# A change to a kernel

A Trainium2 kernel in raw Bass. Each change is traced through the code before it is run; then its result is given, and at the end why.

## The inputs

The reference program's inputs, by name, type and shape:

~~~text
L0_attn_x: float32 [4, 512, 128]
L0_attn_w_qkv: float32 [384, 128]
L0_attn_b_qkv: float32 [384]
L0_attn_w_out: float32 [128, 128]
L0_attn_b_out: float32 [128]
L0_ffn_Wg: float32 [128, 8]
L0_ffn_W1: float32 [8, 128, 256]
L0_ffn_b1: float32 [8, 256]
L0_ffn_W2: float32 [8, 256, 128]
L0_ffn_b2: float32 [8, 128]
L0_c: float32 [4, 128]
L0_wmod: float32 [128, 768]
L1_attn_Wq: float32 [128, 128]
L1_attn_Wk: float32 [128, 128]
L1_attn_Wv: float32 [128, 128]
L1_attn_Wo: float32 [128, 128]
L1_attn_bo: float32 [128]
L1_attn_betas: float32 [1, 4, 1, 1]
L1_attn_mem: float32 [4, 32, 32]
L1_attn_z: float32 [4, 32, 1]
L1_ffn_Wqkv: float32 [6, 128, 3072]
L1_ffn_q_scale: float32 [6, 64]
L1_ffn_k_scale: float32 [6, 64]
L1_ffn_Wo: float32 [6, 1024, 128]
L1_ffn_ln_g: float32 [6, 128]
L1_ffn_ln_b: float32 [6, 128]
L1_ffn_W1: float32 [6, 128, 682]
L1_ffn_b1: float32 [6, 682]
L1_ffn_W2: float32 [6, 341, 128]
L1_ffn_b2: float32 [6, 128]
L1_c: float32 [4, 128]
L1_wmod: float32 [128, 768]
~~~

## The kernel

This version passes the check below. Parts that the changes do not touch are left out, as marked.

~~~python
import math
from contextlib import ExitStack
import numpy as np
import concourse.bass as bass
from concourse import mybir
F32 = mybir.dt.float32
F32R = mybir.dt.float32r
BF16 = mybir.dt.bfloat16
ALU = mybir.AluOpType
ACT = mybir.ActivationFunctionType
AX = mybir.AxisListType
P = 128
B = 4
S = 512
T = S // P
# ... lines 16 to 20 left out
DEPTH, HL, DL, WIN = 6, 16, 64, 32
# ... lines 22 to 64 left out
    def __init__(self, eng, sem, base=0):
        self.eng, self.sem, self.base, self.n = eng, sem, base, 0
# ... lines 67 to 80 left out
def build(nc, ins, out):
    ctx = ExitStack()
    with ctx:
        def sb(name, shape, dt=F32):
            return ctx.enter_context(nc.sbuf_tensor(name, shape, dt))
        def here():
            return (nc.sbuf_base + 31) // 32 * 32
        def sem(name):
            return ctx.enter_context(nc.semaphore(name))
# ... lines 90 to 133 left out
        YT = sb("YT", [P, B * S])
# ... lines 135 to 155 left out
        class Area:
            def __init__(self):
                self.at = 0
            def take(self, *shape, part=P):
                n = int(np.prod(shape))
                v = arena[0:part, self.at:self.at + n]
# ... lines 162 to 212 left out
        def H(b):
            return YT[:, b * S:(b + 1) * S]
        def rows(b):
            return YT[:, b * S:(b + 1) * S].rearrange("p (t k) -> p t k", k=P)
        a = Area()
        xsF, hB = xcur[:, 0, :], hT[:, 0, :]
# ... lines 219 to 232 left out
        ri = a.take(HL)
        PT = a.take(PAIRS, P)
        oT = a.take(PAIRS, 2 * P)
        ge = a.take(FFC, S)
        w1_hi = nc.alloc_sbuf_tensor_at("w1_hi", [P, 2 * DI], F32R, offset=arena_at + 4 * a.at)
        a.take(2 * DI)
        fa = a.take(FFC, S)
        oT_last = Vt[:, 0:2, :].rearrange("p t n -> p (t n)").rearrange("p (a q) -> p a q", q=2 * P)
        V2 = slab[:, 0:G * INNER].rearrange("p (b w f) -> p b w f", b=2, w=G)
        On = slab[:, G * INNER:(G + 1) * INNER]
        fin = rb.rearrange("p k n -> p (k n)").rearrange("p (b s) -> p b s", b=B)
        fout = ra.rearrange("p r k n -> p (r k n)")[:, 0:B * S].rearrange("p (b s) -> p b s", b=B)
        pj = ctx.enter_context(nc.psum_tensor("pj", [P, 2, S], F32))
        tr = ctx.enter_context(nc.psum_tensor("tr", [P, 2, S], F32))
        sc = ctx.enter_context(nc.psum_tensor("sc", [P, 2, S], F32))
        oo = ctx.enter_context(nc.psum_tensor("oo", [P, 2, S], F32))
        STACK = [pj[:, 0], pj[:, 1], tr[:, 0], tr[:, 1]]
        SBANK = [pj[:, 0], pj[:, 1], sc[:, 0]]
        TBANK = [tr[:, 0], tr[:, 1], sc[:, 1]]
        AUX = oo[:, 1]
        ld_const = sem("ld_const")
        ld_late = sem("ld_late")
        ld_x = [sem(f"ld_x{b}") for b in range(B)]
        ld_mid = sem("ld_mid")
        ld_q, ld_k, ld_v, ld_wo, ld_ff = sem("ld_q"), sem("ld_k"), sem("ld_v"), sem("ld_wo"), sem("ld_ff")
        st_out = sem("st_out")
        dve_c, pool_c = sem("dve_c"), sem("pool_c")
        zeroed = sem("zeroed")
        set_tr = sem("set_tr")
        set_ev = sem("set_ev")
        silu_e, silu_d = sem("silu_e"), sem("silu_d")
        x_tr, x_in = sem("x_tr"), sem("x_in")
        mod_ok = sem("mod_ok")
        ln_in, ln_var, ln_rstd, ln_norm, ln_back, ln_out = (
            sem("ln_in"), sem("ln_var"), sem("ln_rstd"), sem("ln_norm"), sem("ln_back"), sem("ln_out"))
        qk_mm, qk_ev, v_mm, v_ev = sem("qk_mm"), sem("qk_ev"), sem("v_mm"), sem("v_ev")
        q_masked = sem("q_masked")
        st_mm, st_hi, st_lo = sem("st_mm"), sem("st_hi"), sem("st_lo")
        scores, biased, probs, p_tr, pe_dve, pe_act, pv_done = (
            sem("scores"), sem("biased"), sem("probs"), sem("p_tr"), sem("pe_dve"), sem("pe_act"),
            sem("pv_done"))
        o_copied, o_tr, o_tok = sem("o_copied"), sem("o_tr"), sem("o_tok")
        of_tr, of_ev, prj, x_add = sem("of_tr"), sem("of_ev"), sem("prj"), sem("x_add")
        elu_m, elu_e, elu_s, mem_mm, mixed = (
            sem("elu_m"), sem("elu_e"), sem("elu_s"), sem("mem_mm"), sem("mixed"))
        am_ok = sem("am_ok")
        lg_mm, lg_sub, lg_exp, routed, s_tr, s_ev = (
            sem("lg_mm"), sem("lg_sub"), sem("lg_exp"), sem("routed"), sem("s_tr"), sem("s_ev"))
        m_h, m_relu, m_bc, m_sc, m_y = (
            sem("m_h"), sem("m_relu"), sem("m_bc"), sem("m_sc"), sem("m_y"))
        gate_out = sem("gate_out")
        gate_in = [sem(f"gate_in{n}") for n in range(NE)]
        y_in = sem("y_in")
        xs_h, xs_m, xs_l, tabs = sem("xs_h"), sem("xs_m"), sem("xs_l"), sem("tabs")
        wh_ok, wl_ok = (sem("wq_h"), sem("wk_h"), sem("wv_h")), (sem("wq_l"), sem("wk_l"), sem("wv_l"))
        pj_mm, sq_ev, rot_ev, ss_ok, qk_rdy, v_cp = (
            sem("pj_mm"), sem("sq_ev"), sem("rot_ev"), sem("ss_ok"), sem("qk_rdy"), sem("v_cp"))
        qk_tr, qk_cp, sc_mm, t_sub, e_exp, ri_ok = (
            sem("qk_tr"), sem("qk_cp"), sem("sc_mm"), sem("t_sub"), sem("e_exp"), sem("ri_ok"))
        e_tr, on_ok, on_tr = sem("e_tr"), sem("on_ok"), sem("on_tr")
        v2_in = (sem("v2_even"), sem("v2_odd"))
        pt_cp, o_mm, o_cp, wo_mm, y_att, xs_f = (
            sem("pt_cp"), sem("o_mm"), sem("o_cp"), sem("wo_mm"), sem("y_att"), sem("xs_f"))
        up_cp, ge_early, ff_early = sem("up_cp"), sem("ge_early"), sem("ff_early")
        ld_w1, w1_h, w1_l, hb_h, hb_l = sem("ld_w1"), sem("w1_h"), sem("w1_l"), sem("hb_h"), sem("hb_l")
        w1_mm, gelu_ev, ff_ev, w2_mm, y_ff = (
            sem("w1_mm"), sem("gelu_ev"), sem("ff_ev"), sem("w2_mm"), sem("y_ff"))
        lnb_in, lnb_var, lnb_rstd, lnb_norm, lnb_back, lnb_out = (
            sem("lnb_in"), sem("lnb_var"), sem("lnb_rstd"), sem("lnb_norm"), sem("lnb_back"), sem("lnb_out"))
        masked, tab_ok = sem("masked"), sem("tab_ok")
        x_fin, f_tr, f_cp = sem("x_fin"), sem("f_tr"), sem("f_cp")
        ln_bn, ln_ag, lnb_bn, lnb_ag = sem("ln_bn"), sem("ln_ag"), sem("lnb_bn"), sem("lnb_ag")
        mx_ok, sm_ok, r_ok, sum_ok = sem("mx_ok"), sem("sm_ok"), sem("r_ok"), sem("sum_ok")
        pow_ok, log_ok, newt = sem("pow_ok"), sem("log_ok"), sem("newt")
        LNA = (ln_in, ln_var, ln_rstd, ln_norm, ln_back, ln_out, ln_bn, ln_ag)
        LNB = (lnb_in, lnb_var, lnb_rstd, lnb_norm, lnb_back, lnb_out, lnb_bn, lnb_ag)
        NORMS = [("A", 0), ("A", 1), ("A", 2), ("B", 0), ("A", 3), ("B", 1), ("B", 2), ("B", 3),
                 ("C", 0), ("C", 1), ("C", 2), ("C", 3), ("D", 0), ("D", 1), ("D", 2), ("D", 3)]
        NORM_AT = {n_: i for i, n_ in enumerate(NORMS)}
        ENTERED = {n_: i for i, n_ in enumerate(n_ for n_ in NORMS if n_[0] != "A")}
        NORM_BANKS = {n_: (sc[:, 1], oo[:, 1]) for n_ in NORMS}
        for b_ in range(B):
            NORM_BANKS["A", b_] = (None, AUX)
            NORM_BANKS["D", b_] = (oo[:, 0], oo[:, 1])
        for b_ in range(B - 1):
            NORM_BANKS["B", b_] = (AUX, AUX)
        NORM_BANKS["D", 0] = (AUX, AUX)
        NORM_BANKS["C", 3] = (oo[:, 0], oo[:, 1])
        LN_COLS = {"A": (CA, SA), "B": (CB, SB), "C": (6 + CA, 6 + SA), "D": (6 + CB, 6 + SB)}
        LD_W = (ld_q, ld_k, ld_v)
        LNB_BANKS = (sc[:, 1], oo[:, 0])
        def wait(eng, s_, v_):
            if v_ > 0:
                eng.wait_ge(s_, v_)
        block = ctx.enter_context(nc.Block())
        N_CONST = []
        NB = DEPTH * B
        NTILE = NB * T
        def LC(m, k, w=P):
            return lcol[0:w, m // B, k:k + 1]
        class Slot:
            def __init__(self, l, b, t):
                self.l, self.b, self.t = l, b, t
                self.n = l * B + b
                self.g = self.n * T + t
                first, last = l == 0, l == DEPTH
                self.later = 0 < l < DEPTH
                self.new = not last
                self.c_ = t < 1 and b == 0 if last else not (first and b == 0 and t < 1)
                self.d_ = t < 2 and b == 0 if last else not (first and b == 0 and t < 2)
                self.m1 = None if (first and b < 1) or (last and b > 0) else self.n - 1
                self.m2 = None if first and b < 2 else self.n - 2
                self.l1 = l if b >= 1 else l - 1
                self.l2 = l if b >= 2 else l - 1
                self.mw, self.iw = (self.n, 0) if t == 3 else (self.m1, t + 1)
                self.lw = l if t == 3 or b >= 1 else l - 1
                self.yw = (b if t == 3 else (b - 1) % B) * S + self.iw * P
                self.y0, self.y1, self.y2 = ((b - k) % B * S for k in range(3))
                self.ahead = None if last or (b == B - 1 and l == DEPTH - 1) else (b + 1) % B * S
        def run_slots(slot):
            for l in range(DEPTH):
                for b in range(B):
                    for t in range(T):
                        slot(Slot(l, b, t))
        TA, TZ, MY, MZ = NTILE - 2, NTILE - 1, NB - 2, NB - 1
        def gated(m, k):
            return m + 1 if m < MY else MY + (m - MY) * FFC + k + 1
        LAST_FF = {MY: (pj, sc, pj), MZ: (pj, sc, tr)}
        LAST_DOWN = {MY: oo[:, 1], MZ: oo[:, 0]}
        LAST_NORM = (tr[:, 0], tr[:, 1])
        LAST_TURN = (oo[:, 0], oo[:, 1], oo[:, 1], pj[:, 0])
        @block.sync
        def _(sp):
# ... lines 366 to 421 left out
            def wo_weights(l):
                wait(sp, wo_mm, l * (T * B))
# ... lines 424 to 448 left out
            def slot(s_):
# ... lines 450 to 452 left out
                layer_end = s_.ahead is not None and b == B - 1 and t == T - 1
# ... lines 454 to 500 left out
        def _(pe):
# ... lines 502 to 545 left out
            def stack_banks(k, b, lo, hi):
                for i in range(lo, hi):
# ... lines 548 to 572 left out
            def group_out(k, g):
                gb = places(k)[3]
                pe.wait_ge(o_copied, gb + g + 1)
                for t in range(T):
                    last = tp(oo[:, 0, t * P:(t + 1) * P], OTs[:, t * P:(t + 1) * P])
# ... lines 578 to 588 left out
            def weigh(k, g, i, lo, hi):
                nh = places(k)[0]
                for j in range(lo, hi):
                    for r in range(4):
                        h, q = 4 * g + r, slice(32 * r, 32 * r + 32)
                        last = mm(oo[q, 0, i * P:(i + 1) * P], VH[(h // nh + k) % 2][:, j, h % nh, :],
# ... lines 595 to 640 left out
            def first_layer(h):
# ... lines 642 to 644 left out
                if b < B - 1:
# ... lines 646 to 657 left out
                    for f, i in enumerate(FILL.get(r, ())):
# ... lines 659 to 662 left out
                        stack(0, b + 1, i, oo[:, 0] if f else AUX)
                    if r == 12:
                        pe.wait_ge(o_tok, h // 4 - 1)
                        value_rows(0, b + 1, oo[:, 0])
# ... lines 667 to 704 left out
            def down(j):
                b, n = divmod(j, NE)
                if n == 0:
# ... lines 708 to 712 left out
                    mm(oo[:, 0], mb2[:, :], sT[0:NE, :], stop=False)
                pe.wait_ge(m_sc, j + 1)
                for c in range(2):
                    last = mm(oo[:, 0], mw2[:, n, c, :], hsc[:, j % 2, c, :], start=False,
                              stop=(n == NE - 1 and c == 1))
                last.then_inc(m_y, 1)
            def beside(b, n):
# ... lines 720 to 735 left out
                if b >= 2:
# ... lines 737 to 739 left out
                    if n == 3:
                        memory(b - 2, (sc[:, 1], oo[:, 1]))
# ... lines 742 to 773 left out
            def second_layer():
# ... lines 775 to 797 left out
                out_turn(1, 1, oo[:, 0])
# ... lines 799 to 802 left out
                out_project(1, 1, oo[:, 0])
# ... lines 804 to 827 left out
                for u in range(2):
                    mm(sc[:, u], ident[:, :], YT[:, 0:S])
# ... lines 830 to 902 left out
            def values(n, g, t, i):
# ... lines 904 to 907 left out
                for pr in range(4 * i, 4 * i + 4):
                    for u in range(2):
                        d = slice(u * DL, (u + 1) * DL)
                        for w in range(G):
                            q = slice(w * WIN, (w + 1) * WIN)
                            last = mm(oo[q, u, pr * DL:(pr + 1) * DL], PT[d, pr, q],
# ... lines 914 to 925 left out
            def slot(s_):
                l, b, t, n, g = s_.l, s_.b, s_.t, s_.n, s_.g
                new, c_, d_, m1, m2 = s_.new, s_.c_, s_.d_, s_.m1, s_.m2
# ... lines 929 to 938 left out
                        pe.wait_ge(qk_cp, g * 4)
                    turn_both(g, t, 0)
                def turn_k():
                    if d_:
                        pe.wait_ge(pt_cp, (g - 1) * 2)
                    else:
                        pe.wait_ge(qk_cp, (g - 1) * 4 + 2)
                    turn_both(g - 1, t - 1, 1)
                def probs():
                    pe.wait_ge(e_exp, g - 1)
                    for j in range(2):
                        if c_:
                            pe.wait_ge(qk_cp, (g - 1) * 4 + j + 1)
                        else:
                            pe.wait_ge(o_cp, (g - 3) * 2 + j + 1)
                        turn_probs(g - 2, j)
                def values_(i):
                    if i == 0 and s_.mw is not None:
                        pe.wait_ge(y_att, s_.mw * T + s_.iw + 1)
                    if i == 0 and t == 0 and m2 is not None:
                        pe.wait_ge(lnb_out, m2 + 1)
                    if i == 0 and 1 <= t < 3 and m2 is not None:
                        pe.wait_ge(up_cp, m2 * 4 + 2 * t)
                    if i == 0 and t == 3 and m2 is not None:
                        pe.wait_ge(ff_ev, gated(m2, 2))
                    values(n2, g - 2, t2, i)
                def out_():
                    if c_:
                        pe.wait_ge(qk_cp, g * 4)
                    else:
                        pe.wait_ge(pt_cp, (g - 1) * 2)
                    turn_out(g - 2)
                def wo_quarter(m, i):
                    pe.wait_ge(o_cp, (m * T + i + 1) * 2)
                    tok, held = slice(i * P, (i + 1) * P), slice(i % 2 * P, (i % 2 + 1) * P)
                    for p_ in range(PAIRS):
                        last = mm(oo[:, 1, tok], wo[:, p_, :], oT[:, p_, held], start=(p_ == 0),
                                  stop=(p_ == PAIRS - 1))
                    last.then_inc(wo_mm, 1)
                def ff_down(m):
                    pe.wait_ge(ff_ev, gated(m, 2))
                    pe.wait_ge(ff_early, m + 1)
                    if b == 2:
                        pe.wait_ge(ld_ff, s_.l2 * 48 + 48)
                    pe.wait_ge(t_sub, g - 1)
                    for k, (o, w) in enumerate(CH):
                        last = mm(sc[:, 0], w2[0:w, k, :], fa[0:w, k, :], start=(k == 0), stop=(k == FFC - 1))
                    last.then_inc(w2_mm, 1)
                if b == 0 and t == 0:
                    pe.wait_ge(wl_ok[0], l + 1)
                queries(0)
                if s_.mw is not None:
                    if b == 0 and t == 3:
                        pe.wait_ge(ld_wo, l * 16 + 16)
                    if 1 <= t < 3 and m2 is not None:
                        pe.wait_ge(up_cp, m2 * 4 + 2 * t - 1)
                    if t == 3 and m2 is not None:
                        pe.wait_ge(gelu_ev, gated(m2, 2))
                    wait(pe, on_ok, g * 2 - 4)
                    wo_quarter(s_.mw, s_.iw)
                if t == 3 and m1 is not None:
                    pe.wait_ge(t_sub, g - 1)
                    pe.wait_ge(xs_f, m1 + 1)
                    norm_in(LNB, LNB_BANKS[0], xsF)
                queries(1)
                if g > 0:
                    crossing(g, 1)
                if g == 1:
                    turn_both(0, 0, 0)
                if t == 3 and m2 is not None:
                    ff_down(m2)
                if d_:
                    probs()
                if b == 0 and t == 0:
                    pe.wait_ge(wl_ok[1], l + 1)
                project(g, t, 2)
                if g == 0:
                    crossing(g, 1)
                if g == 2:
                    pe.wait_ge(y_in, B + 1)
                if d_:
                    values_(0)
                project(g, t, 3)
                crossing(g, 2)
                if c_:
                    turn_k()
                if d_:
                    values_(1)
                if b == 0 and t == 0:
                    pe.wait_ge(wl_ok[2], l + 1)
                project(g, t, 4)
                if g == 1:
                    pe.wait_ge(zeroed, 10)
                if c_:
                    window_scores(g - 1, (t - 1) % T, 0)
                if d_:
                    out_()
                if t < 3 and m2 is not None:
                    if b == 2 and t == 0:
                        pe.wait_ge(w1_l, s_.l2 + 1)
                    if t == 0:
                        pe.wait_ge(hb_h, m2 + 1)
                    pe.wait_ge(on_ok, g * 2 - 2)
                    ff_up(m2, t, oo)
                if t == 3 and m1 is not None:
                    pe.wait_ge(on_ok, g * 2 - 2)
                    norm_back(LNB, LNB_BANKS[1], m1)
                if c_:
                    window_scores(g - 1, (t - 1) % T, 1)
                if c_:
                    turn_q()
                project(g, t, 5)
            def final(b):
                pe.wait_ge(x_fin, b + 1)
                for t in range(T):
                    last = tp(LAST_TURN[b][:, t * P:(t + 1) * P], fin[:, b, t * P:(t + 1) * P])
                last.then_inc(f_tr, 1)
            def last_out_project(lo, hi):
                tok = slice(lo * P, hi * P)
                for p_ in range(PAIRS):
                    held = oT[:, p_, P:2 * P] if lo == 1 else oT_last[:, p_, :]
                    last = mm(oo[:, 0 if lo == 1 else 1, tok], wo[:, p_, :], held, start=(p_ == 0),
                              stop=(p_ == PAIRS - 1))
                last.then_inc(wo_mm, 1)
            def last_down(m):
                for k, (o, w) in enumerate(CH):
                    pe.wait_ge(ff_ev, gated(m, k))
                    last = mm(LAST_DOWN[m], w2[0:w, k, :], fa[0:w, k, :], start=(k == 0), stop=(k == FFC - 1))
                last.then_inc(w2_mm, 1)
            def drain():
                pe.wait_ge(v_cp, TZ * 2 + 2)
                pe.wait_ge(hb_h, MY + 1)
                ff_up(MY, 0, LAST_FF[MY][0])
                pe.wait_ge(e_exp, TA + 1)
                for j in range(2):
                    pe.wait_ge(qk_cp, TZ * 4 + j + 1)
                    turn_probs(TA, j)
                values(NB - 1, TA, T - 2, 0)
                pe.wait_ge(pt_cp, TA * 2 + 2)
                turn_both(TZ, T - 1, 1)
                values(NB - 1, TA, T - 2, 1)
                window_scores(TZ, T - 1, 0)
                window_scores(TZ, T - 1, 1)
                pe.wait_ge(qk_cp, TZ * 4 + 4)
                turn_out(TA)
                final(0)
                final(1)
                pe.wait_ge(e_exp, TZ + 1)
                for j in range(2):
                    pe.wait_ge(o_cp, TA * 2 + j + 1)
                    turn_probs(TZ, j)
                pe.wait_ge(f_cp, 2)
                values(NB - 1, TZ, T - 1, 0)
                values(NB - 1, TZ, T - 1, 1)
                pe.wait_ge(t_sub, TZ + 1)
                ff_up(MY, 1, LAST_FF[MY][1])
                pe.wait_ge(pt_cp, TZ * 2 + 2)
                turn_out(TZ)
                last_out_project(1, 2)
                pe.wait_ge(o_cp, NTILE * 2)
                last_out_project(2, 4)
                pe.wait_ge(ff_ev, gated(MY, 0))
                ff_up(MY, 2, LAST_FF[MY][2])
                pe.wait_ge(xs_f, MZ + 1)
                norm_in(LNB, LAST_NORM[0], xsF)
                last_down(MY)
                norm_back(LNB, LAST_NORM[1], MZ)
                pe.wait_ge(hb_h, MZ + 1)
                for k in range(FFC):
                    ff_up(MZ, k, LAST_FF[MZ][k])
                final(2)
                last_down(MZ)
                final(B - 1)
            run_slots(slot)
            drain()
        @block.vector
        def _(ve):
            v = nc.vector
            def ln_stats(sems, bank, k, entered):
                if entered is not None:
                    ve.wait_ge(sems[0], entered + 1)
                for t in range(T):
                    last = v.bn_stats(stats[:, t, :], bank[:, t * P:(t + 1) * P])
                last.then_inc(sems[6], 1)
                ve.wait_ge(sems[6], k + 1)
                for t in range(T):
                    last = v.bn_aggr(mv[:, t, :], stats[:, t, :])
                last.then_inc(sems[7], 1)
            def ln_apply(sems, bank, k):
                ve.wait_ge(sems[2], k + 1)
                for t in range(T):
                    last = v.tensor_scalar(xn[:, t, :], bank[:, t * P:(t + 1) * P], mv[:, t, 0:1],
                                           rstd[:, t:t + 1], ALU.subtract, ALU.mult)
                last.then_inc(sems[3], 1)
            def ln_first(m, b):
                if m == "A":
                    ve.wait_ge(ld_x[b], 16)
                    ln_stats(LNA, H(b), NORM_AT[m, b], None)
                else:
                    ln_stats(LNA, NORM_BANKS[m, b][0], NORM_AT[m, b], ENTERED[m, b])
            def ln_second(m, b):
                k = NORM_AT[m, b]
                if k >= 1:
                    ve.wait_ge(ln_back, k)
                ln_apply(LNA, H(b) if m == "A" else NORM_BANKS[m, b][0], k)
            ch = Chain(ve, dve_c)
            for u_ in range(2):
                v.memset(VH[u_][:, :, 0:H0, D0 + 1:PADH], 0.0)
                v.memset(VH[u_][:, :, 0:H0, D0:D0 + 1], 1.0)
            v.memset(wst[:, :, :, :, 3 * GW:P], 0.0)
            ln_first("A", 0)
            ve.wait_ge(silu_e, 2)
            ch.do(v.tensor_scalar(cw[:, 1], cw[:, 0], 1.0, None, ALU.add))
            ch.do(v.reciprocal(cw[:, 0], cw[:, 1]))
            v.tensor_tensor(cw[:, 2], cw[:, 0], cT[:, :, :], ALU.mult).then_inc(silu_d, 1)
            ch.do(v.tensor_scalar(beta[:, 2, :], beta[:, 1, :], 1.0, None, ALU.add))
            ch.do(v.reciprocal(beta[:, 1, :], beta[:, 2, :]))
            ch.do(v.tensor_scalar(beta[:, 2, :], beta[:, 1, :], -1.0, 1.0, ALU.mult, ALU.add))
            for g in range(2):
                ve.wait_ge(set_tr, g + 1)
                v.tensor_copy(wT[:, 4 * g:4 * g + 4, :], tr[:, g].rearrange("p (a b) -> p a b", b=P)
                              ).then_inc(set_ev, 1)
            ve.wait_ge(set_ev, 2)
            for k in range(2):
                for j in range(2):
                    for c in range(3):
                        v.tensor_scalar(wst[:, k, j, :, c * GW:(c + 1) * GW],
# ... lines 1166 to 1176 left out
            for j in (CA, CB, 6 + CA, 6 + CB):
                v.tensor_scalar(modT[:, :, j], modT[:, :, j], 1.0, None, ALU.add)
# ... lines 1179 to 1187 left out
            for j in (GA, GB, 6 + GA, 6 + GB):
                ins_ = v.scalar_tensor_tensor(out=modT[:, :, j], in0=gsgn[:, :, j], scalar=-1.0,
                                              in1=modT[:, :, j], op0=ALU.add, op1=ALU.mult)
            ch.do(ins_)
            ve.sem_inc(mod_ok, 1)
            def low(k, b, i, bank):
# ... lines 1194 to 1197 left out
                v.scalar_tensor_tensor(out=dst, in0=bank[q], scalar=bst[q, k, j, g_:g_ + 1],
                                       in1=dst, op0=ALU.add, op1=ALU.subtract).then_inc(st_lo, 1)
            def value_rows(k, b, bank):
# ... lines 1201 to 1204 left out
                if k == 0:
                    for t in range(T):
                        ins_ = v.tensor_tensor(dst[:, t, :, 0:d], src[:, t],
                                               bv[:, :].rearrange("p (h d) -> p h d", d=d), ALU.add)
# ... lines 1209 to 1211 left out
            def stack_banks(k, b, lo, hi):
                for i in range(lo, hi):
# ... lines 1214 to 1217 left out
            def elu_sum(b):
                ve.wait_ge(elu_e, b + 1)
                v.scalar_tensor_tensor(out=sqT, in0=qTs, scalar=0.0, in1=eq_, op0=ALU.max,
                                       op1=ALU.add).then_inc(elu_s, 1)
            def memory(b, banks):
                ve.wait_ge(mem_mm, b + 1)
                for t in range(T):
                    z = (t % 2) * (P + H1) + P
                    ins_ = v.tensor_scalar(den[:, t, :], banks[t // 2][:, z:z + H1], 1e-6, None, ALU.add)
# ... lines 1227 to 1237 left out
            def mix(b):
# ... lines 1239 to 1245 left out
                v.tensor_tensor(o_, o_, AM(b), ALU.add).then_inc(mixed, 1)
            def add_out(k, b, bank):
                ve.wait_ge(prj, k * B + b + 1)
                g_ = 6 * k + GA
                ch.do(v.tensor_scalar(tmp[:, :], bank, bout[:, k:k + 1], modT[:, b, g_:g_ + 1],
                                      ALU.add, ALU.mult))
                v.tensor_tensor(X(b), X(b), tmp[:, :], ALU.add).then_inc(x_add, 1)
            def group_out(k, g):
# ... lines 1254 to 1259 left out
                i_ = oo[:, 0].rearrange("p (t h d) -> p t h d", t=T, d=PADH)
# ... lines 1261 to 1268 left out
            def heads(k, h0, h1, first, each):
                nh, hb, sbs, gb = places(k)
                bias = (alibi, causal)[k]
                for h in range(h0, h1 + 1):
                    first(h)
                    for i in range(T):
                        if h < h1:
# ... lines 1276 to 1280 left out
                            v.tensor_tensor_reduce(out=Ssb[:, n % 4, 0:w], in0=SBANK[n % 3][:, 0:w],
                                                   in1=bias[:, S - w:S], scale=-1.0, scalar=3e38,
                                                   op0=ALU.add, op1=ALU.min,
# ... lines 1284 to 1304 left out
            def first_layer(h):
# ... lines 1306 to 1308 left out
                if b < B - 1:
# ... lines 1310 to 1312 left out
                    for f, i in enumerate(FILL.get(r, ())):
                        low(0, b + 1, i, oo[:, 0] if f else AUX)
                    if r == 12:
                        value_rows(0, b + 1, oo[:, 0])
# ... lines 1317 to 1339 left out
            def route_sum(b):
                ve.wait_ge(lg_exp, b + 1)
                ch.do(v.tensor_reduce(rs4[:, 1], R[1], AX.X, ALU.add))
# ... lines 1343 to 1350 left out
            def route_pick(b, n):
                if n == 0:
                    pick(2, 3, 3, 4, 5, 0)
                else:
                    ch.do(v.scalar_tensor_tensor(out=R[6], in0=R[5], scalar=-2.0, in1=R[2], op0=ALU.mult,
                                                 op1=ALU.add))
                    pick(6, 4, 7, 8, 9, 1)
            def route_out(b):
                v.tensor_tensor(R[10], R[5], R[9], ALU.add)
                ch.do(v.tensor_tensor(rs4[:, 5], rs4[:, 3], rs4[:, 4], ALU.add))
# ... lines 1361 to 1363 left out
            def add_experts(b):
                ve.wait_ge(m_y, (b + 1) * NE)
                ch.do(v.tensor_scalar(tmp[:, :], oo[:, 0], modT[:, b, GB:GB + 1], None, ALU.mult))
                v.tensor_tensor(X(b), X(b), tmp[:, :], ALU.add).then_inc(x_add, 1)
            def experts():
                for j in range(NE * B):
# ... lines 1370 to 1393 left out
                    if b >= 2:
# ... lines 1395 to 1398 left out
                        if n == 3:
                            memory(b - 2, (sc[:, 1], oo[:, 1]))
# ... lines 1401 to 1417 left out
            def second_layer():
# ... lines 1419 to 1437 left out
                add_out(1, 1, oo[:, 0])
# ... lines 1439 to 1471 left out
            def table_rows(l, dst):
                for k in range(2):
                    qv = qks[:, k, l:l + 1, :]
                    v.tensor_tensor(dst[:, 2 * k], rot[:, 2 * k], qv.broadcast_to([P, T, DL]), ALU.mult)
                    for u in range(2):
                        h_ = slice(u * DL // 2, (u + 1) * DL // 2)
                        o_ = slice((1 - u) * DL // 2, (2 - u) * DL // 2)
                        last = v.tensor_tensor(dst[:, 2 * k + 1, :, h_], rot[:, 2 * k + 1, :, h_],
                                               qks[:, k, l:l + 1, o_].broadcast_to([P, T, DL // 2]),
                                               ALU.mult)
                return last
            stack_banks(0, 0, 0, 5)
            value_rows(0, 0, sc[:, 0])
            stack_banks(0, 0, 5, 8)
            heads(0, 0, B * H0, first_before, first_layer)
            ve.wait_ge(ld_late, n_late)
            experts()
            second_layer()
            def rotate(g, t, c):
                k, hf = c // 2, c % 2
                wait(ve, sum_ok, g * 2 + k - 1)
                ve.wait_ge(sq_ev, g * 4 + c + 1)
                src = pj[:, c % 2].rearrange("p (h u d) -> p h u d", u=2, d=DL // 2)
                tc_ = rtab[:, 2 * k, t, :].rearrange("p (u d) -> p u d", u=2)
                ts_ = rtab[:, 2 * k + 1, t, :].rearrange("p (u d) -> p u d", u=2)
                wide = [P, PAIRS, 2, DL // 2]
                co = slice(hf * S, (hf + 1) * S)
                v.tensor_tensor(ra[:, t % 2, k, co].rearrange("p (h u d) -> p h u d", u=2, d=DL // 2), src,
                                tc_.unsqueeze(1).broadcast_to(wide), ALU.mult)
                v.tensor_tensor(rb[:, k, co].rearrange("p (h u d) -> p h u d", u=2, d=DL // 2),
                                src[:, :, ::-1, :], ts_.unsqueeze(1).broadcast_to(wide), ALU.mult
                                ).then_inc(rot_ev, 1)
            def lengths(g, c):
                k, hf = c // 2, c % 2
                v.tensor_reduce(ss[:, k, hf * PAIRS:(hf + 1) * PAIRS, 0],
                                sq[:, c % 2].rearrange("p (h d) -> p h d", d=DL), AX.X, ALU.add
                                ).then_inc(ss_ok, 1)
            def clamp(g, k):
                ve.wait_ge(ss_ok, g * 4 + 2 * k + 2)
                wait(ve, qk_rdy, g * 2 - 2 + k + 1)
                v.tensor_reduce(rr[:, k, :], ss[:, k, :, :], AX.X, ALU.max).then_inc(r_ok, 1)
            def soft1(g):
                ve.wait_ge(sc_mm, g + 1)
                s_v = sc[:, :, :].rearrange("p u (a b) -> p (u a) b", b=2 * WIN)
                v.tensor_reduce(mx, s_v, AX.X, ALU.max).then_inc(mx_ok, 1)
                ve.wait_ge(mx_ok, g + 1)
                v.tensor_tensor(Tm.rearrange("p (a u) b -> p u a b", u=2),
                                sc[:, :, :].rearrange("p u (a b) -> p u a b", b=2 * WIN),
                                mx.rearrange("p (u a) -> p u a", u=2).unsqueeze(3)
                                .broadcast_to([P, 2, PAIRS, 2 * WIN]), ALU.subtract).then_inc(t_sub, 1)
            def row_sums(g):
                ve.wait_ge(e_exp, g + 1)
                v.tensor_reduce(sm, Ex, AX.X, ALU.add).then_inc(sm_ok, 1)
            def inverse_sums(g):
                ve.wait_ge(sm_ok, g + 1)
                v.reciprocal(ri, sm).then_inc(ri_ok, 1)
            def weighted(g):
                ve.wait_ge(ri_ok, g + 1)
                wait(ve, on_tr, g * 2)
                ve.wait_ge(o_mm, g + 1)
                for i in range(2):
                    a_ = slice(i * PAIRS // 2, (i + 1) * PAIRS // 2)
                    v.tensor_tensor(On.rearrange("p (a u d) -> p u a d", u=2, d=DL)[:, :, a_],
                                    oo[:, :, :].rearrange("p u (a d) -> p u a d", d=DL)[:, :, a_],
                                    ri.rearrange("p (a u) -> p u a", u=2)[:, :, a_].unsqueeze(3)
                                    .broadcast_to([P, 2, PAIRS // 2, DL]), ALU.mult).then_inc(on_ok, 1)
# ... lines 1538 to 1547 stand in the diff
                v.scalar_tensor_tensor(out=fa[0:w, k, :], in0=bank[0:w, 0], scalar=LC(m, 3 + k, w),
                                       in1=ge[0:w, k, :], op0=ALU.add, op1=ALU.mult).then_inc(ff_ev, 1)
            def slot(s_):
                l, b, t, n, g = s_.l, s_.b, s_.t, s_.n, s_.g
# ... lines 1552 to 1559 stand in the diff
                if t == 3 and m2 is not None:
                    ff_gate(m2, 2, oo)
                rotate(g, t, 0)
                if t == 3 and m1 is not None:
                    ln_stats(LNB, LNB_BANKS[0], m1, m1)
                if s_.mw is not None:
                    add_attention()
                lengths(g, 0)
                crossing(g, 1)
                if g == 0:
                    crossing(g, 2)
                rotate(g, t, 1)
                lengths(g, 1)
                if g > 0:
                    crossing(g, 2)
                if g == 0:
                    ve.wait_ge(zeroed, 10)
                if t == 3 and m1 is not None:
                    ln_apply(LNB, LNB_BANKS[0], m1)
                if t == 3 and m2 is not None:
                    y = YT[:, s_.y2:s_.y2 + S]
                    ve.wait_ge(w2_mm, m2 + 1)
                    v.scalar_tensor_tensor(out=y, in0=sc[:, 0], scalar=LC(m2, 2), in1=y,
                                           op0=ALU.add, op1=ALU.add).then_inc(y_ff, 1)
                if b == 0 and t == 0:
                    ve.wait_ge(tab_ok, l * 2 + 2)
                wait(ve, qk_tr, (g - 2) * 4 + 4)
                rotate(g, t, 2)
                if b == 0 and t == 0:
                    weights_low(l, 2)
                if d_:
                    row_sums(g - 2)
                clamp(g, 0)
                if d_:
                    inverse_sums(g - 2)
                    weighted(g - 2)
                rotate(g, t, 3)
                lengths(g, 2)
                crossing(g, 3)
# ... lines 1599 to 1606 stand in the diff
            def final_sum(b):
                if b == 0:
                    ve.wait_ge(sum_ok, NTILE * 2)
                ve.wait_ge(y_ff, (DEPTH - 1) * B + b + 2)
                v.scalar_tensor_tensor(out=fin[:, b, :], in0=YT[:, b * S:(b + 1) * S],
                                       scalar=modT[:, b, 6 + GB:7 + GB], in1=XT[:, b * S:(b + 1) * S],
                                       op0=ALU.mult, op1=ALU.add).then_inc(x_fin, 1)
            def final_copy(b):
                ve.wait_ge(f_tr, b + 1)
                v.tensor_copy(fout[:, b, :], LAST_TURN[b]).then_inc(f_cp, 1)
            def last_attention(lo, hi):
                b = (B - 1) * S
                part = YT[:, b + lo * P:b + hi * P]
                ve.wait_ge(wo_mm, MZ * T + lo + 1)
                v.tensor_tensor(part, oo[:, 0 if lo == 1 else 1, lo * P:hi * P], part, ALU.add).then_inc(y_att, 1)
            def last_sum(m):
                b = m % B * S
                ve.wait_ge(w2_mm, m + 1)
                v.scalar_tensor_tensor(out=YT[:, b:b + S], in0=LAST_DOWN[m], scalar=LC(m, 2),
                                       in1=YT[:, b:b + S], op0=ALU.add, op1=ALU.add).then_inc(y_ff, 1)
            def drain():
                final_sum(0)
                final_sum(1)
                row_sums(TA)
                inverse_sums(TA)
                weighted(TA)
                soft1(TZ)
                final_copy(0)
                final_copy(1)
                row_sums(TZ)
                inverse_sums(TZ)
                weighted(TZ)
                ff_gate(MY, 0, LAST_FF[MY][0])
                ff_gate(MY, 1, LAST_FF[MY][1])
                last_attention(1, 2)
                last_attention(2, 4)
                ln_stats(LNB, LAST_NORM[0], MZ, MZ)
                ff_gate(MY, 2, LAST_FF[MY][2])
                ln_apply(LNB, LAST_NORM[0], MZ)
                last_sum(MY)
                final_sum(2)
                for k in range(FFC):
                    ff_gate(MZ, k, LAST_FF[MZ][k])
                final_copy(2)
                last_sum(MZ)
                final_sum(3)
                final_copy(3)
            run_slots(slot)
            drain()
        @block.scalar
        def _(ac):
            def act(o, i, f, **k):
                return nc.scalar.activation(o, i, f, **k)
            def function_tables(which):
                nc.scalar.add_instruction(mybir.InstLoadActFuncSet(
                    name=nc.get_next_instruction_name(), act_func_set_id=which, ins=[], outs=[]))
            function_tables(LOG_EXP)
            ac.wait_ge(ld_const, n_const)
            act(cw[:, 0], cT[:, :, :], ACT.Exp, scale=-1.0).then_inc(silu_e, 1)
            act(beta[:, 1, :], beta[:, 0, :], ACT.Exp, scale=-1.0).then_inc(silu_e, 1)
# ... lines 1667 to 1679 left out
            def stack_banks(k, b, lo, hi):
                for i in range(lo, hi):
# ... lines 1682 to 1691 left out
            def group_out(k, g):
# ... lines 1693 to 1696 left out
                act(OTs, oo[:, 0], ACT.Copy).then_inc(o_copied, 1)
# ... lines 1698 to 1723 left out
            def first_layer(h):
# ... lines 1725 to 1727 left out
                if b < B - 1:
                    if r == 2:
                        norm_end("A", b + 1)
                    for f, i in enumerate(FILL.get(r, ())):
                        high(0, b + 1, i, oo[:, 0] if f else AUX)
# ... lines 1733 to 1767 left out
            def second_layer():
# ... lines 1769 to 1778 left out
                out_copy(1, 1, oo[:, 0])
# ... lines 1780 to 1783 left out
                def ending(h):
# ... lines 1785 to 1788 left out
                    if h == 16:
# ... lines 1790 to 1792 left out
                        shifted(xs_hi, YT[:, 0:S], 0, P).then_inc(xs_h, 1)
# ... lines 1794 to 1808 left out
            def shifted(dst, y, lo, hi):
                act(dst[0:hp, lo:hi], y[0:hp, lo:hi], ACT.Copy)
                a_ = max(lo, 1)
                return act(dst[hp:P, a_:hi], y[hp:P, a_ - 1:hi - 1], ACT.Copy)
# ... lines 1813 to 1877 left out
            def slot(s_):
                l, b, t, n, g = s_.l, s_.b, s_.t, s_.n, s_.g
                new, c_, d_, m1, m2 = s_.new, s_.c_, s_.d_, s_.m1, s_.m2
                g2, t2 = g - 2, (t - 2) % T
                layer_end = s_.ahead is not None and b == B - 1 and t == T - 1
# ... lines 1883 to 1916 left out
                if c_ and t == 3:
                    if m2 is not None:
                        ac.wait_ge(y_ff, m2 + 2)
                    if m1 is not None:
                        ac.wait_ge(lnb_norm, m1 + 1)
# ... lines 1922 to 1928 left out
                if s_.ahead is not None and t == 1:
# ... lines 1930 to 1932 left out
                    shifted(xs_hi, YT[:, s_.ahead:s_.ahead + S], 0, P).then_inc(xs_h, 1)
                if t == 2 and m2 is not None:
# ... lines 1935 to 1940 left out
                if t == 0:
                    wait(ac, pj_mm, n * (6 * T))
                    shifted(xs_hi, YT[:, s_.y0:s_.y0 + S], P, S).then_inc(xs_h, 1)
                wait(ac, o_mm, g - T + 2)
                copy_v(g, t, 0)
                if d_:
                    wait(ac, wo_mm, g2 - 1)
                    take_out(g2, t2, 0)
                    take_out(g2, t2, 1)
                if t < 2 and m2 is not None:
# ... lines 1951 to 1953 left out
                    take_up(m2, t, oo)
                if t == 2 and m2 is not None:
                    gelu(m2, 2, oo)
                    function_tables(LOG_EXP)
                if t == 3 and m1 is not None:
                    ln_finish(LNB, LNB_BANKS[1], m1, LC(m1, 0), LC(m1, 1), hB)
                    hidden_high(m1)
# ... lines 1961 to 1965 left out
            def drain():
# ... lines 1967 to 1987 left out
                ac.wait_ge(y_att, MZ * T + 3)
                shifted(xsF, YT[:, (B - 1) * S:B * S], 0, S).then_inc(xs_f, 1)
                gelu(MY, 2, LAST_FF[MY][2])
                ln_finish(LNB, LAST_NORM[1], MZ, LC(MZ, 0), LC(MZ, 1), hB)
                hidden_high(MZ)
                for k in range(FFC):
                    gelu(MZ, k, LAST_FF[MZ][k])
# ... lines 1995 to 1997 left out
        def _(gp):
# ... lines 1999 to 2004 left out
            def power(sems, k):
                gp.wait_ge(sems[7], k + 1)
                p_.tensor_scalar(rstd[:, :], mv[:, :, 1], 1.0, EPS, ALU.mult, ALU.add).then_inc(sems[1], 1)
# ... lines 2008 to 2025 left out
            for area in (xs_hi[:, 0:1].bitcast(F32), xs_lo[:, 0:1].bitcast(F32), xsF[:, 0:1],
# ... lines 2027 to 2032 left out
            def add_parts(g, t, k):
                gp.wait_ge(rot_ev, g * 4 + 2 * k + 2)
                r_ = ra[:, t % 2, k, :]
                p_.tensor_tensor(r_, r_, rb[:, k, :], ALU.add).then_inc(sum_ok, 1)
            def newton(g, k):
# ... lines 2038 to 2042 left out
                p_.tensor_scalar(rl[:, k, :], rl[:, k, :], -0.5, 1.5, ALU.mult, ALU.add).then_inc(newt, 1)
# ... lines 2044 to 2051 left out
            def low_half(k, y, lo, hi):
                gp.wait_ge(xs_h, k)
                hp = P // 2
                p_.tensor_tensor(xs_lo[0:hp, lo:hi], y[0:hp, lo:hi], xs_hi[0:hp, lo:hi], ALU.subtract
                                 ).then_inc(xs_m, 1)
                gp.wait_ge(xs_m, k)
                a_ = max(lo, 1)
                p_.tensor_tensor(xs_lo[hp:P, a_:hi], y[hp:P, a_ - 1:hi - 1], xs_hi[hp:P, a_:hi], ALU.subtract
# ... lines 2060 to 2073 left out
            def tables(l):
                wait(gp, tab_ok, l * 2)
                for k in range(2):
                    qv = qks[:, k, l:l + 1, :]
                    p_.tensor_tensor(rnext[:, 2 * k], rot[:, 2 * k], qv.broadcast_to([P, T, DL]), ALU.mult)
                    for u in range(2):
                        h_ = slice(u * DL // 2, (u + 1) * DL // 2)
                        o_ = slice((1 - u) * DL // 2, (2 - u) * DL // 2)
                        last = p_.tensor_tensor(rnext[:, 2 * k + 1, :, h_], rot[:, 2 * k + 1, :, h_],
                                                qks[:, k, l:l + 1, o_].broadcast_to([P, T, DL // 2]), ALU.mult)
                last.then_inc(tabs, 1)
            def slot(s_):
                l, b, t, n, g = s_.l, s_.b, s_.t, s_.n, s_.g
                if t == 3 and s_.m1 is not None:
                    power(LNB, s_.m1)
# ... lines 2089 to 2091 left out
                if t == 0 and s_.m2 is not None:
# ... lines 2093 to 2096 left out
                if t == 0:
                    low_half(n * 2 + 2, YT[:, s_.y0:s_.y0 + S], P, S)
                if s_.ahead is not None and t == 1:
                    low_half(n * 2 + 3, YT[:, s_.ahead:s_.ahead + S], 0, P)
                if b == B - 1 and t == 2 and l < DEPTH - 1:
                    tables(l + 1)
                if s_.ahead is not None and b == B - 1 and t == T - 1:
# ... lines 2104 to 2107 left out
                if t == 2 and s_.m2 is not None:
# ... lines 2109 to 2113 left out
                if s_.ahead is not None and b == B - 1 and t == T - 1:
# ... lines 2115 to 2118 left out
            low_half(1, YT[:, 0:S], 0, P)
# ... lines 2120 to 2126 left out
            power(LNB, MZ)
            hidden_low(MZ)
# ... lines 2129 to 2146 left out
~~~

## The check

Each version is built for the chip and then run in the instruction-level simulator with its race detector on. The run must end, and the outputs must be finite and agree with the reference within bounds. A version can fail by a data race, a semaphore race, a deadlock, NaN or inf, wrong values, a read of memory that it has not written, or a refusal by the build. The simulator fills memory that was never written with NaN and refuses most reads of bytes that still belong to an earlier tile.

## Change 1, to the kernel above

~~~diff
--- before.py
+++ after.py
@@ -1538,10 +1538,6 @@
             def weights_low(l, k):
                 ve.wait_ge(wh_ok[k], l + 1)
                 v.tensor_tensor(w_lo[:, k, :], wqkv[:, k, :], w_hi[k][:, :], ALU.subtract).then_inc(wl_ok[k], 1)
-            def shift_hidden(m, y):
-                ve.wait_ge(y_att, m * T + T)
-                v.tensor_copy(xsF[0:P // 2, :], YT[0:P // 2, y:y + S])
-                v.tensor_copy(xsF[P // 2:P, 1:S], YT[P // 2:P, y:y + S - 1]).then_inc(xs_f, 1)
             def ff_gate(m, k, bank):
                 w = CH[k][1]
                 ve.wait_ge(gelu_ev, gated(m, k))
@@ -1552,8 +1548,17 @@
                 new, c_, d_, m1, m2 = s_.new, s_.c_, s_.d_, s_.m1, s_.m2
                 def add_attention():
                     part = YT[:, s_.yw:s_.yw + P]
+                    lo, hi, h_ = s_.iw * P, (s_.iw + 1) * P, P // 2
                     ve.wait_ge(wo_mm, s_.mw * T + s_.iw + 1)
-                    v.tensor_tensor(part, oo[:, 1, s_.iw * P:(s_.iw + 1) * P], part, ALU.add).then_inc(y_att, 1)
+                    if t == 3 and m1 is not None:
+                        ve.wait_ge(lnb_in, m1 + 1)
+                    v.tensor_tensor(xsF[0:h_, lo:hi], oo[0:h_, 1, lo:hi], part[0:h_, :], ALU.add)
+                    n_ = min(P, S - 1 - lo)
+                    last = v.tensor_tensor(xsF[h_:P, lo + 1:lo + 1 + n_], oo[h_:P, 1, lo:lo + n_],
+                                           part[h_:P, 0:n_], ALU.add)
+                    if s_.iw == T - 1:
+                        last.then_inc(xs_f, 1)
+                    v.tensor_tensor(part, oo[:, 1, lo:hi], part, ALU.add).then_inc(y_att, 1)
                 if b == 0 and t == 0:
                     ve.wait_ge(tab_ok, l * 2 + 1)
                 wait(ve, qk_tr, (g - 2) * 4 + 2)
@@ -1599,8 +1604,6 @@
                 lengths(g, 3)
                 clamp(g, 1)
                 crossing(g, 4)
-                if t == 2 and m1 is not None:
-                    shift_hidden(m1, s_.y1)
                 if c_:
                     soft1(g - 1)
             ve.sem_inc(y_ff, 1)
~~~

### Trace

1. The hunks.
- Hunk 1 removes `shift_hidden`: its `y_att` wait, two VectorE copies from `YT` into `xsF`, and the `xs_f` increment.
- Hunk 2 extends `add_attention`: a `lnb_in` wait at `t == 3`, two adds from PSUM `oo[:, 1]` and `YT` into `xsF`, and `xs_f` incremented at `iw == 3`. The add into `part` with `y_att` follows them.
- Hunk 3 removes the `shift_hidden` call at `t == 2`.

2. Indices. With T=4, B=4, DEPTH=6: NB=24, MY=22, MZ=23. `self.mw, self.iw = (self.n, 0) if t == 3 else (self.m1, t + 1)`.
- n=0, t=0..2: mw is None, so no call.
- n=0, t=3: (0,0), m1 None.
- n=1, t=0,1,2: (0,1), (0,2), (0,3). n=1, t=3: (1,0), m1=0.
- n=23, t=0..2: (22,1..3). n=23, t=3: (23,0), m1=22.

So quarter 0 of item m is written one n earlier than its quarters 1 to 3.

3. Shapes. For iw=0: lo=0, hi=128, `n_`=min(128,511)=128, and the upper half goes to columns 1..128. For iw=3: lo=384, `n_`=min(128,127)=127, columns 385..511, inside S=512. The four quarters cover lower columns 0..511 and upper columns 1..511, the ranges of the removed copies. Upper column c+1 receives `oo` column c plus `YT` column c, the sum that the old code copied after the add. `yw` is `b*S` at t=3 and `(b-1)%B*S + iw*P` otherwise, which is item mw's region. The values agree.

4. Operands. Each new add has one PSUM input and one SBUF input. The Trainium skill, "PSUM — Partial Sum Buffer", allows VectorE one tensor input from PSUM. Output and both inputs start together at partition 0 or 64. With a single SBUF tensor input, neither add is the two-SBUF-input, different-quadrant form that can hang. Column offsets count whole elements. Legal.

5. Count of `xs_f`. One increment at t=2 for n=1..23 (m=0..22) gives 23, as before. PE waits `pe.wait_ge(xs_f, m1 + 1)` at t=3: n=1 needs 1, n=23 needs 23. In the drain, ScalarE's `shifted(xsF, ...).then_inc(xs_f, 1)` gives 24 = MZ+1. ScalarE first waits `y_att >= MZ * T + 3` = 95. The slots give 23*4+1 = 93, and two `last_attention` calls give 95. That wait therefore lies after VectorE's 23rd increment, and the count is unambiguous.

6. Does the quarter-0 write at t=3 overwrite `xsF` while PE reads item m1 from it? PE at t=3 runs `norm_in(LNB, LNB_BANKS[0], xsF)` for m1, and VectorE then writes item n, columns 0..128. The new line `ve.wait_ge(lnb_in, m1 + 1)` guards this. Just before, `ln_stats(LNB, LNB_BANKS[0], m1, m1)` already waits `sems[0]` = `lnb_in` for m1+1. The body of `norm_in` is left out. `ln_stats` reads the finished bank after that value, so the increment follows PE's reads of `xsF`. At n=1 the value is 1, at n=23 it is 23. Quarters 1 to 3, in the next n, stand behind the same wait on the VectorE queue. Closed by that wait.

7. Deadlock? The `lnb_in` wait repeats a value already passed. `xs_f` now fires earlier in slot t=2 than it did. The removed `ve.wait_ge(y_att, m * T + T)` released nothing. No cycle is added.

8. What went with the removed wait? `y_att >= m*4+4` ordered the copies after VectorE's own writes to `YT`. The new adds read `part` before that write, so they need the earlier writer instead. For layer l ≥ 1 it is the `y_ff` add at t=3 of slot n = m-4+2, about two items earlier. The add into `part` read the same bytes at the same queue position. Many VectorE instructions lie between. PE's `wo_quarter` and the `wo_mm` wait lie downstream as well, though part of that chain is in lines left out. No new producer is involved.

9. Neighbours on VectorE: the two new adds read `part`, and the next instruction overwrites `part` with no wait between. Is that a hazard? It is a write after a read on one engine. The Trainium skill, "PSUM — Partial Sum Buffer", states that the VectorE queue is strict FIFO. "VectorE: DVE Perf Modes" describes each op draining its pipe before the next starts, and warns that this does not make a read after a write safe. Here the earlier instructions only read `part`, and their inputs are consumed before the later write issues. No new instruction reads what its neighbour wrote: the two `xsF` writes cover partitions 0..63 and 64..127, and VectorE does not read them. On the same-engine question the printed kernel has `v.tensor_reduce(mx, ...)` waiting only for read-after-write, by `mx_ok`. How the detector treats a same-engine write after a read, the Trainium skill does not say. This is the residual risk.

10. PSUM bank `oo[:, 1]`. The new reads come after `wo_mm >= mw*4+iw+1` and before the instruction that increments `y_att`. PE's next write to that bank is in `values_(0)`, which waits `y_att >= s_.mw * T + s_.iw + 1`: 1 at g=3, 4 at g=6, 93 at g=95. The increment sits on the last of the three adds, with the two new ones ahead of it in the FIFO. Could ScalarE touch the bank meanwhile? Its `take_up`/`gelu` on `oo` precede `wo_quarter`, through `up_cp` and `gelu_ev`. VectorE's `ff_gate(m2, 2, oo)` is on the same queue. The window is unchanged, since it still ends at `y_att`.

11. Does `xs_f` cover all of `xsF`? It rides on the upper add of quarter 3. The lower add of quarter 3 and the earlier quarters are ahead on the same FIFO; the removed code also signalled on the second of two writes. PE reads upper column 0 too, which neither version writes here. The GpSimd loop over `xsF[:, 0:1]` appears to set it, with its body left out. VectorE's first lower write to column 0 is now at g=3, after `ve.wait_ge(zeroed, 10)` at g=0. Ordered.

12. The first write to `xsF` moves from g=6 to g=3. `xsF` aliases `xcur[:, 0, :]`. Is an earlier user of `xcur` still live at g=3? The uses of `xcur` are left out. By g=3 VectorE has waited `wo_mm >= 1`, so PE is past `second_layer`. PE also waited `y_in >= B + 1` at g=2, which precedes `wo_quarter` at g=3. No printed access to `xcur` falls between g=3 and g=6.

13. The drain. At g=95 VectorE writes `xsF` quarter 0 of item 23 after `lnb_in >= 23`. ScalarE later rewrites `xsF` after `y_att >= 95`. That value comes from VectorE instructions behind the g=95 write, so the two writes are ordered. ScalarE reads `YT` for b=3, complete at 95.

14. Weighing. Values, counts and bounds agree, and no printed line shows a fault that is certain. Two possible ones remain: the unwaited same-engine overwrite of `part` (step 9), and an unseen user of `xcur` before g=6 (step 12). The riskiest new cross-engine access is the quarter-0 write to `xsF` at t=3 against PE's `norm_in` read, closed by `ve.wait_ge(lnb_in, m1 + 1)`. The forecast is a pass, with a data race as the likeliest alternative.

Verdict before the run: it passes the check (chance of passing: 66 in 100).

### Result

The version failed with a data race.

~~~text
RaceCondition: Single-core race (core 0)
WRITE(YT) without proper synchronization with prior op READ(YT) which is DVE instruction #1499, but this WRITE is only synchronized with DVE instructions through #1495.
Prior Instruction I-31846 : DVE TensorTensor wait:S[wo_mm]>=1 out=[dt.float32@xcur_set:[[1024, 64], [1, 128]]] in=[dt.float32@oo_set+512:[[1024, 64], [1, 128]], dt.float32@YT_set:[[2048, 64], [1, 128]]] op=AluOpType.add 
Current Instruction I-31848 : DVE TensorTensor out=[dt.float32@YT_set:[[2048, 128], [1, 128]]] in=[dt.float32@oo_set+512:[[1024, 128], [1, 128]], dt.float32@YT_set:[[2048, 128], [1, 128]]] op=AluOpType.add  update:S[y_att]++1
~~~

## Trying a fix

Step 9 names this fault as its residual risk: the add into `part` (I-31848) overwrites YT that the first `xsF` add (#1499, I-31846) reads, while DVE is synchronized only through #1495. A repair can supply a completion wait after both `xsF` adds, in every quarter.

~~~diff
--- before.py
+++ after.py
@@ -1557,6 +1557,7 @@
                     last = v.tensor_tensor(xsF[h_:P, lo + 1:lo + 1 + n_], oo[h_:P, 1, lo:lo + n_],
                                            part[h_:P, 0:n_], ALU.add)
+                    ch.do(last)
                     if s_.iw == T - 1:
-                        last.then_inc(xs_f, 1)
+                        ve.sem_inc(xs_f, 1)
                     v.tensor_tensor(part, oo[:, 1, lo:hi], part, ALU.add).then_inc(y_att, 1)
                 if b == 0 and t == 0:
~~~

`ch.do` on the second add counts it on `dve_c` and, judging by its use in `add_out`, waits at once, so both reads end before `part` is written. `xs_f` then follows that wait, as `mod_ok` does, and its counts stay 23 plus one. The body of `Chain` is left out, and an earlier user of `xcur` could still show in quarters 1 to 3. The removed `y_att` wait seems covered by `w2_mm`. A pass is likely. Chance of passing: 85 in 100.

The patched version passed the check.

The run bears out that a wait after both `xsF` adds removes the reported race, and that `ch.do` with `sem_inc` keeps `xs_f` in order for the check; the patched version was not run on a chip. Immediate waiting was inferred from `ch.do`'s printed uses, since `Chain`'s body is left out. The new `xsF` adds stay. The wait gives the detector the order it asks for; a chip likely keeps this pair in order without it, as the section below explains. No other printed place shows the slip.

## Why change 1 failed

The deciding rule comes from the message: for the race detector, queue order does not order a DVE write behind an earlier DVE read; a wait or an explicit drain must. In the original kernel this add had no such reader just ahead of it, since `shift_hidden` read `YT` afterwards, behind `y_att`.

On a chip likely only the checker objects (not run). The Trainium skill, "VectorE: DVE Perf Modes", says an instruction whose inputs start in another quadrant than the previous reads waits for all earlier Vector instructions. The overwrite starts at partition 0, after reads at 64. The page calls this a model, and the message grants no such ordering.

The trace in hindsight. Step 9 found the pair and let it go: "their inputs are consumed before the later write issues". That was inferred from FIFO order and the pipe drain. On the chip it likely holds for this pair, because the overwrite is held, but the race detector counts neither queue order nor the drain. The step then left the detector's rule open and the forecast went to a pass, although the diff showed three consecutive adds, two reading `part` and one writing it, with no `wait_ge` between them. Its example of `mx` does not show that such a wait is needless: `soft1` waits on `sc_mm` before that reduce, and on PE `probs()` waits on `e_exp` before the scores, which likely puts the overwrite of `mx` behind its earlier read (the lines that raise `sc_mm` and `e_exp` are left out).

Step 14's "no printed line shows a fault that is certain" was false under the check: the missing wait is the same on every schedule, from g=3 on. The counts in steps 5, 6 and 10 (23, 24, 93, 95) recount correctly. Step 14's second suspicion (step 12), a live user of `xcur` before g=6, was not borne out by the check: the patched version also first writes `xsF` at g=3, and it passed.

To carry over. When a change in raw Bass puts a new VectorE read of a buffer ahead of a VectorE instruction that overwrites it, look for a semaphore incremented by the read, or by a later compute instruction on that queue, and waited on before the write, directly or through a chain of waits on other engines, or for an explicit drain between the two. The race detector does not accept queue order for that pair.
